# A change to a kernel

A Trainium2 kernel in raw Bass. Each change is traced through the code before it is run; then its result is given, and at the end why.

## The kernel

This version passes the check below.

~~~python
import concourse.bass as bass
from concourse import mybir
from contextlib import ExitStack
def build(nc, dense_ctx, ids, tables, W_top1, b_top1, W_top2, b_top2, W_top3,
          W0, b0, W1, b1, W2, b2, out):
    f32 = mybir.dt.float32
    f32r = mybir.dt.float32r
    i32 = mybir.dt.int32
    ALU = mybir.AluOpType
    ACT = mybir.ActivationFunctionType
    AX = mybir.AxisListType
    BATCH, F = ids.shape
    D = tables[0].shape[1]
    ND = dense_ctx.shape[1]
    O = W0.shape[0]
    H = O // 2
    P = 128
    NBLK = BATCH // P
    DS = 8
    SPB = D // DS
    NSUP = NBLK * SPB
    W = DS * P
    HW = W // 2
    QW = W // 4
    OFF = (0, 0, F // 2, F // 2)
    FAR = (3, 7, 11, 15)
    NX, NH = 4, 4
    TURN = 4
    T1, T2 = W_top1.shape[1], W_top2.shape[1]
    M1, M2 = T1 // P, T2 // P
    L1 = [(i, t) for i in range(NX) for t in range(NH)]
    L0 = [0, None, 1, 2, 3]
    N0, N1 = len(L0), len(L1)
    STEP = N1 + N0
    PLAIN, CUT = 0, 1
    CUTS = (1, 4, 7, 10, 13, 19)
    FOLD = N1 + L0.index(None)
    KIND = [CUT if p in CUTS or p == FOLD else PLAIN for p in range(STEP)]
    RING = [4, 4]
    NRAW = 2
    assert all(SPB * KIND.count(k) % RING[k] == 0 for k in (PLAIN, CUT))
    assert SPB * KIND.count(CUT) % NRAW == 0
    GRP = 2
    PE_IN, DVE_IN, HI_IN = 4, 6, 6
    AFTER = {PE_IN: [0], PE_IN + 1: [1]}
    def runs(n, f):
        start = 0
        for p in range(1, n + 1):
            if p == n or any(b != a + 1 for a, b in zip(f(p - 1), f(p))):
                yield start, p - start
                start = p
    def x_row(i, p):
        b, r = divmod(p, 32)
        return (r + OFF[b] + (FAR[b] if i is None else i)) % F
    def PIECES(t):
        k = TURN * t
        return [(0, k, P - 16), (P - 16, P - 16 + k, 16 - k), (P - k, 0, k)]
    NPIECES = 3 * (NH - 1)
    NARR = 1 + 3 + sum(1 for i in L0 if i is not None for b in range(4) for _ in
                       runs(32, lambda r: (x_row(i, 32 * b + r), x_row(None, 32 * b + r)))) \
        + sum(1 for i, t in L1 for _ in runs(P, lambda p: (x_row(i, p), (p + TURN * t) % H)))
    ctx = ExitStack()
    with ctx:
        def sb(name, shape, dt=f32):
            return ctx.enter_context(nc.sbuf_tensor(name, shape, dt))
        def ps(name, shape):
            return ctx.enter_context(nc.psum_tensor(name, shape, f32))
        def sem(name):
            return ctx.enter_context(nc.semaphore(name))
        ids_all = sb("ids_all", [P, NBLK * F], i32)
        ids_cur = sb("ids_cur", [P, F], i32)
        dense_all = sb("dense_all", [P, NBLK * ND])
        e_gather = sb("e_gather", [P, F * D])
        e_work = sb("e_work", [P, D, P])
        dense_work = sb("dense_work", [P, 32])
        xs = sb("xs", [P, 2, NX, W])
        y_arr = sb("y_arr", [P, W])
        xm = sb("xm", [P, W])
        xq = sb("xq", [P, 4, QW])
        hs = sb("hs", [P, 2, NH, W])
        plain = sb("plain", [P, RING[PLAIN], W])
        raw = sb("raw", [P, NRAW, W])
        high = sb("high", [P, RING[CUT], W], f32r)
        low = sb("low", [P, RING[CUT], W], f32r)
        direct = sb("direct", [P, W])
        dsum = sb("dsum", [P, 2, P])
        z1h = sb("z1h", [P, HW])
        v2 = sb("v2", [P, QW])
        r2 = sb("r2", [P, QW])
        acc2 = sb("acc2", [P, QW])
        zs = sb("zs", [P, BATCH])
        zsx = sb("zsx", [64, BATCH])
        NPL, NCU = KIND.count(PLAIN), KIND.count(CUT)
        w_plain = sb("w_plain", [P, NPL, O])
        w_high = sb("w_high", [P, NCU, O], f32r)
        w_low = sb("w_low", [P, NCU, O], f32r)
        w2q = sb("w2q", [P, 2, P])
        wt1a = sb("wt1a", [P, T1])
        wt1b = sb("wt1b", [64, T1])
        wt2 = sb("wt2", [P, M1, T2])
        wt3 = sb("wt3", [P, M2])
        b0c = sb("b0c", [P, 1])
        b1c = sb("b1c", [P, 1])
        b2c = sb("b2c", [4, 1])
        bt1 = sb("bt1", [P, M1])
        bt2 = sb("bt2", [P, M2])
        ident = sb("ident", [P, P])
        sel4 = sb("sel4", [P, 4])
        stage = hs[:, :, :, :].rearrange("p a b c -> p (a b c)")
        w0s = stage[:, 0:F * F]
        w1s = stage[:, F * F:F * F + H * F]
        w1p = stage[:, F * F + H * F:F * F + 2 * H * F]
        w0p = stage[:, F * F + 2 * H * F:F * F + 2 * H * F + N0 * P]
        h1 = stage[:, 0:M1 * HW].rearrange("p (m c) -> p m c", m=M1)
        h2 = stage[:, M1 * HW:(M1 + M2) * HW].rearrange("p (m c) -> p m c", m=M2)
        y = stage[0:1, (M1 + M2) * HW:(M1 + M2) * HW + BATCH]
        Z0 = ps("Z0", [P, W])
        Z1 = ps("Z1", [P, W])
        TP = ps("TP", [P, 2 * HW])
        G = ps("G", [P, HW])
        S = ps("S", [P, HW])
        ids_in = sem("ids_in")
        w_in = sem("w_in")
        small_in = sem("small_in")
        const_ready = sem("const_ready")
        pool_step = sem("pool_step")
        gathered = sem("gathered")
        pool_held = sem("pool_held")
        sp_held = sem("sp_held")
        e_ready = sem("e_ready")
        w_arranged = sem("w_arranged")
        w_turned = sem("w_turned")
        w_cut = sem("w_cut")
        w_ready = sem("w_ready")
        t_done = sem("t_done")
        t_evac = sem("t_evac")
        dense_ready = sem("dense_ready")
        plain_done = sem("plain_done")
        raw_done = sem("raw_done")
        high_done = sem("high_done")
        low_done = sem("low_done")
        used = [sem("plain_used"), sem("cut_used")]
        h_ready = sem("h_ready")
        d0_ready = sem("d0_ready")
        y_in = sem("y_in")
        x_in = [None] + [sem(f"x_in{i}") for i in range(1, NX)]
        h_in = [sem("h_in0"), sem("h_in1")]
        z1h_ready = sem("z1h_ready")
        d1_ready = sem("d1_ready")
        summed = sem("summed")
        zs_low = sem("zs_low")
        zs_high = sem("zs_high")
        g_done = sem("g_done")
        v_done = sem("v_done")
        s_done = sem("s_done")
        r_ready = sem("r_ready")
        r_free = sem("r_free")
        zs_ready = sem("zs_ready")
        top1_done = sem("top1_done")
        h1_ready = sem("h1_ready")
        top2_done = sem("top2_done")
        h2_ready = sem("h2_ready")
        top3_done = sem("top3_done")
        y_ready = sem("y_ready")
        y_out = sem("y_out")
        def count(kind, n, s, last, p):
            return n * (SPB * KIND.count(kind)) + fixed(kind, s, last, p)
        def fixed(kind, s, last, p):
            l0 = KIND[N1:].count(kind)
            return 2 * l0 + s * KIND.count(kind) + KIND[:p].count(kind) \
                - (l0 if last and s == SPB - 1 else 0)
        def window(s, last, into):
            yield from ((s, p) for p in range(into, STEP if more(s, last) else N1))
            if not (last and s == SPB - 1):
                yield from ((s + 1, p) for p in range(into))
        def more(s, last):
            return not (last and s + 2 >= SPB)
        block = ctx.enter_context(nc.Block())
        @block.sync
        def _(sp):
            sp.dma_start(ids_all[:, :].rearrange("p (n f) -> p n f", f=F),
                         ids.rearrange("(n p) f -> p n f", p=P)).then_inc(ids_in, 16)
            sp.dma_start(w0s, W0).then_inc(w_in, 16)
            sp.dma_start(w1s[0:H, :], W1[H:O, :]).then_inc(w_in, 16)
            sp.dma_start(w1s[H:O, :], W1[0:H, :]).then_inc(w_in, 16)
            loads = [
                (dense_all[:, :].rearrange("p (n f) -> p n f", f=ND),
                 dense_ctx.rearrange("(n p) f -> p n f", p=P)),
                (b0c[:, :], b0.rearrange("(p a) -> p a", a=1)),
                (b1c[0:H, :], b1[H:O].rearrange("(p a) -> p a", a=1)),
                (b1c[H:O, :], b1[0:H].rearrange("(p a) -> p a", a=1)),
                (b2c[:, :], b2.rearrange("(p a) -> p a", a=1).to_broadcast([4, 1])),
                (wt1a[0:H, :], W_top1[H:2 * H, :]),
                (wt1a[H:O, :], W_top1[0:H, :]),
                (wt2[:, :, :], W_top2.rearrange("(k p) n -> p k n", p=P)),
                (wt3[:, :], W_top3.rearrange("(k p) a -> p (k a)", p=P)),
                (bt1[:, :], b_top1.rearrange("(k p) -> p k", p=P)),
                (bt2[:, :], b_top2.rearrange("(k p) -> p k", p=P)),
            ]
            for dst, src in loads:
                sp.dma_start(dst, src, allow_slow_non_contiguous=dst.shape[-1] < 8)\
                    .then_inc(small_in, 16)
            sp.wait_ge(const_ready, 3)
            w2v = W2.rearrange("a (h m) -> (a h) m", m=F)
            for q in range(4):
                half, c = divmod(q, 2)
                for at, n in runs(F, lambda r: (x_row(0, 32 * q + r),)):
                    m = x_row(0, 32 * q + at)
                    sp.dma_start(w2q[half * H:(half + 1) * H, c, 32 * q + at:32 * q + at + n],
                                 w2v[:, m:m + n]).then_inc(small_in, 16)
            sp.dma_start(wt1b[0:ND, :], W_top1[2 * H + 1:2 * H + 1 + ND, :]).then_inc(small_in, 16)
            sp.dma_start(wt1b[32:36, :], W_top1[2 * H:2 * H + 1, :].to_broadcast([4, T1])).then_inc(small_in, 16)
            def wait(semaphore, value):
                sp.wait_ge(semaphore, value)
                sp.sem_inc(sp_held, 1)
            def spread_x(slot, m, y_used, x_used):
                x0 = xs[:, slot, 0, :]
                wait(t_evac, m * GRP + GRP)
                y_used()
                for b in range(4):
                    src = 64 * (b // 2) + FAR[b]
                    sp.dma_start(y_arr[32 * b:32 * b + 32, :], x0[src:src + 32, :]).then_inc(y_in, 16)
                for half in range(2):
                    sp.dma_start(xm[64 * half:64 * half + 64, :], x0[64 - 64 * half:128 - 64 * half, :])\
                        .then_inc(y_in, 16)
                for i in range(1, NX):
                    x_used(i)
                    for b in range(4):
                        src = 64 * (b // 2) + i
                        sp.dma_start(xs[32 * b:32 * b + 32, slot, i, :], x0[src:src + 32, :])\
                            .then_inc(x_in[i], 16)
            def spread_h(slot, m):
                wait(h_ready, m * 2 + 2)
                for t in range(1, NH):
                    for dst, src, n in PIECES(t):
                        sp.dma_start(hs[dst:dst + n, slot, t, :], hs[src:src + n, slot, 0, :])\
                            .then_inc(h_in[slot], 16)
            for m in range(2):
                def y_used():
                    if m:
                        sp.wait_ge(plain_done, KIND[N1:].count(PLAIN))
                        sp.wait_ge(raw_done, KIND[N1:].count(CUT))
                spread_x(m, m, y_used, lambda i: None)
                spread_h(m, m)
            def one_block(n, last):
                for s in range(SPB):
                    if not more(s, last):
                        continue
                    def products(p):
                        wait(plain_done, count(PLAIN, n, s, last, p))
                        wait(raw_done, count(CUT, n, s, last, p))
                    spread_x(s % 2, n * SPB + (s + 2), lambda: products(0),
                             lambda i: products(NH * (i + 1)))
                    spread_h(s % 2, n * SPB + (s + 2))
            with sp.Fori(0, NBLK - 1) as n:
                one_block(n, False)
            one_block(NBLK - 1, True)
            sp.wait_ge(y_ready, BATCH // HW)
            sp.dma_start(out.rearrange("b a -> a b"), y).then_inc(y_out, 16)
            sp.wait_ge(y_out, 16)
        NSMALL = (13 + 6) * 16
        READY = 4
        @block.gpsimd
        def _(pool):
            pool.sem_inc(r_free, 1)
            def held():
                pool.sem_inc(pool_held, 1)
            def gather(m, fields):
                held()
                for f in fields:
                    nc.gpsimd.indirect_dma_start(
                        e_gather[:, f * D:(f + 1) * D], None, tables[f],
                        bass.IndirectOffsetOnAxis(ids_cur[:, f:f + 1], 0)).then_inc(gathered, 16)
                pool.wait_ge(gathered, m * (16 * F) + 16 * (fields[-1] + 1))
            nc.gpsimd.memset(wt1b[:, :], 0.0).then_inc(const_ready, 1)
            nc.gpsimd.memset(w2q[:, :, :], 0.0).then_inc(const_ready, 1)
            nc.gpsimd.memset(dense_work[:, :], 0.0).then_inc(const_ready, 1)
            pool.wait_ge(ids_in, 16)
            nc.gpsimd.tensor_copy(ids_cur[:, :], ids_all[:, 0:F]).then_inc(pool_step, 1)
            pool.wait_ge(pool_step, 1)
            gather(0, range(F))
            nc.gpsimd.memset(ident[:, :], 0.0).then_inc(pool_step, 1)
            pool.wait_ge(pool_step, 2)
            nc.gpsimd.affine_select(out=ident[:, :], in_=ident[:, :], compare_op=ALU.not_equal,
                                    fill=1.0, base=0, pattern=[[-1, P]], channel_multiplier=1)\
                .then_inc(const_ready, 1)
            nc.gpsimd.memset(zsx[:, :], 0.0).then_inc(const_ready, 1)
            nc.gpsimd.memset(sel4[:, :], 0.0).then_inc(pool_step, 1)
            pool.wait_ge(pool_step, 3)
            for q in range(4):
                nc.gpsimd.memset(sel4[32 * q:32 * q + 32, q:q + 1], 1.0).then_inc(const_ready, 1)
            eg = e_gather[:, :].rearrange("p (f d) -> p d f", d=D)
            def arrange(m):
                for half, first, to in ((0, 0, 0), (1, F // 2, 0), (1, 0, F // 2)):
                    n = F - first if half == 0 else F // 2
                    dst = e_work[:, :, 64 * half:64 * half + 64].rearrange("p d (b r) -> p d b r", b=2)
                    src = eg[:, :, first:first + n].unsqueeze(2).to_broadcast([P, D, 2, n])
                    nc.gpsimd.tensor_copy(dst[:, :, :, to:to + n], src).then_inc(e_ready, 1)
                nc.gpsimd.tensor_copy(dense_work[:, 0:ND], dense_all[:, bass.ds(m * ND, ND)])\
                    .then_inc(e_ready, 1)
                pool.wait_ge(e_ready, m * READY + READY)
            def fetch_ids(m, at):
                nc.gpsimd.tensor_copy(ids_cur[:, :], ids_all[:, bass.ds(m * F, F)])\
                    .then_inc(pool_step, 1)
                at += 1
                pool.wait_ge(pool_step, at)
                return at
            pool.wait_ge(const_ready, 9)
            pool.wait_ge(small_in, NSMALL)
            arrange(0)
            at = fetch_ids(1, 3)
            gather(1, range(F))
            BEGUN = at
            lo, hi = slice(0, H), slice(H, O)
            def add_direct(rows, count, slot, m, s):
                dst, src = zs[rows, bass.ds(m * P, P)], dsum[rows, slot, :]
                held()
                if s == 0:
                    nc.gpsimd.tensor_copy(dst, src).then_inc(count, 1)
                else:
                    nc.gpsimd.tensor_tensor(dst, dst, src, ALU.add).then_inc(count, 1)
                pool.wait_ge(count, m * SPB + (s + 1))
            def add_both(n, s, last):
                pool.wait_ge(summed, n * SPB + (s + 3))
                add_direct(lo, zs_low, s % 2, n, s)
                if more(s, last):
                    add_direct(hi, zs_high, s % 2, n + (s + 2) // SPB, (s + 2) % SPB)
            def add_layer2(n, s):
                rows = slice(32, 36)
                pool.wait_ge(r_ready, n * SPB + (s + 1))
                if s == 0:
                    held()
                    nc.gpsimd.tensor_copy(acc2[rows, :], r2[rows, :]).then_inc(r_free, 1)
                else:
                    nc.gpsimd.tensor_tensor(acc2[rows, :], acc2[rows, :], r2[rows, :], ALU.add)\
                        .then_inc(r_free, 1)
                pool.wait_ge(r_free, n * SPB + (1 + s + 1))
                if s == SPB - 1:
                    held()
                    nc.gpsimd.tensor_tensor(zsx[rows, bass.ds(n * P, P)], acc2[rows, 0:P],
                                            acc2[rows, P:2 * P], ALU.add).then_inc(zs_ready, 1)
                    pool.wait_ge(zs_ready, n + 1)
            BLOCK = 1
            SPREAD = {1: range(0, 8), 2: range(8, 20), 3: range(20, F)}
            def one_block(n, at, copy, fetch, last):
                for s in range(SPB):
                    if s == 1 and copy:
                        pool.wait_ge(t_done, n * (SPB * GRP) + SPB * GRP)
                        held()
                        arrange(n + 1)
                    if s == 1 and fetch:
                        at = fetch_ids(n + 2, at)
                    if fetch and s in SPREAD:
                        gather(n + 2, SPREAD[s])
                    add_both(n, s, last)
                    add_layer2(n, s)
                return at
            for g in range(2):
                pool.wait_ge(summed, g + 1)
                add_direct(hi, zs_high, g, 0, g)
            with pool.Fori(0, NBLK - 2) as n:
                one_block(n, n * BLOCK + BEGUN, True, True, False)
            at = one_block(NBLK - 2, (NBLK - 2) * BLOCK + BEGUN, True, False, False)
            one_block(NBLK - 1, at, False, False, True)
        @block.scalar
        def _(act):
            def evac_t(slot, q, gi, n_dense):
                act.wait_ge(t_done, gi + (q + 1))
                if q == 0 and n_dense is not None:
                    nc.scalar.activation(zsx[0:ND, bass.ds(n_dense * P, P)],
                                         S[32:32 + ND, QW:QW + P], ACT.Copy).then_inc(dense_ready, 1)
                for c in range(2):
                    rows = slice(32 * (2 * q + c), 32 * (2 * q + c) + 32)
                    nc.scalar.activation(xq[rows, slot, :],
                                         TP[rows, q * HW + c * QW:q * HW + (c + 1) * QW], ACT.Copy)
                half = slice(q * HW, (q + 1) * HW)
                nc.scalar.activation(xs[:, slot % 2, 0, half], TP[:, half], ACT.Copy)\
                    .then_inc(t_evac, 1)
            def evac_z0(slot, g, tiles, sums):
                act.wait_ge(used[KIND[-1]], tiles + RING[KIND[-1]])
                for part in range(2):
                    nc.scalar.activation(hs[part * H:(part + 1) * H, slot, 0, :], Z0[0:H, :], ACT.Relu,
                                         bias=b0c[0:H, :]).then_inc(h_ready, 1)
                if sums is not None:
                    act.wait_ge(summed, sums)
                nc.scalar.activation(direct[H:O, :], Z0[H:O, :], ACT.Relu,
                                     bias=b0c[H:O, :]).then_inc(d0_ready, 1)
            def high_part(n_before, fix):
                act.wait_ge(raw_done, n_before + (fix + 1))
                act.wait_ge(used[CUT], n_before + (fix + 1))
                nc.scalar.activation(high[:, fix % RING[CUT], :], raw[:, fix % NRAW, :], ACT.Copy)\
                    .then_inc(high_done, 1)
            def high_parts(n, last, tiles):
                for s, p in tiles:
                    if KIND[p] == CUT:
                        high_part(n * (SPB * KIND.count(CUT)), fixed(CUT, s, last, p))
            act.sem_inc(z1h_ready, 1)
            act.wait_ge(small_in, NSMALL)
            act.wait_ge(const_ready, 9)
            l0 = [KIND[N1:].count(k) for k in (PLAIN, CUT)]
            for g in range(2):
                for q in range(GRP):
                    evac_t(g, q, g * GRP, 0 if g == 0 else None)
                for c in range(l0[CUT]):
                    high_part(0, g * l0[CUT] + c)
                evac_z0(g, g, (g + 1) * l0[KIND[-1]], 1 if g else None)
            high_parts(0, False, [(0, p) for p in range(HI_IN)])
            def one_block(n, last):
                for s in range(SPB):
                    g = n * SPB + s
                    tiles = list(window(s, last, HI_IN))
                    lead = HI_IN - PE_IN
                    for p in range(PE_IN, N1):
                        if tiles and (more(s, last) or p + lead < N1):
                            high_parts(n, last, [tiles.pop(0)])
                        for q in AFTER.get(p, []) if more(s, last) else []:
                            if q == 0:
                                for kind, done in ((PLAIN, plain_done), (CUT, raw_done)):
                                    act.wait_ge(done, count(kind, n, s, last, NH))
                            evac_t((s + 2) % 4, q, n * (SPB * GRP) + (s + 2) * GRP,
                                   n + 1 if s + 2 == SPB else None)
                    act.wait_ge(used[KIND[N1 - 1]],
                                count(KIND[N1 - 1], n, s, last, N1) + RING[KIND[N1 - 1]])
                    act.wait_ge(summed, n * SPB + (s + 2))
                    nc.scalar.activation(direct[0:H, :], Z1[0:H, :], ACT.Relu,
                                         bias=b1c[0:H, :]).then_inc(d1_ready, 1)
                    for half in range(2):
                        last_half = nc.scalar.activation(
                            z1h[half * H:(half + 1) * H, :], Z1[H:O, half * HW:(half + 1) * HW],
                            ACT.Relu, bias=b1c[H:O, :])
                    last_half.then_inc(z1h_ready, 1)
                    high_parts(n, last, tiles[:-lead] if more(s, last) else [])
                    if more(s, last):
                        evac_z0(s % 2, n * SPB + (s + 2), count(KIND[-1], n, s, last, STEP),
                                n * SPB + (s + 2))
                        tiles = tiles[-lead:]
                    high_parts(n, last, tiles)
                    act.wait_ge(s_done, g + 1)
                    act.wait_ge(r_free, g + 1)
                    nc.scalar.activation(r2[32:36, :], S[0:4, 0:QW], ACT.Relu,
                                         bias=b2c[:, :]).then_inc(r_ready, 1)
            with act.Fori(0, NBLK - 1) as n:
                one_block(n, False)
            one_block(NBLK - 1, True)
            with act.Fori(0, BATCH // HW) as c:
                for m in range(M1):
                    act.wait_ge(top1_done, c * M1 + (m + 1))
                    src = (Z0, Z1)[m // 2][:, m % 2 * HW:(m % 2 + 1) * HW]
                    nc.scalar.activation(h1[:, m, :], src, ACT.Relu, bias=bt1[:, m:m + 1])\
                        .then_inc(h1_ready, 1)
                for m in range(M2):
                    act.wait_ge(top2_done, c * M2 + (m + 1))
                    nc.scalar.activation(h2[:, m, :], TP[:, m * HW:(m + 1) * HW], ACT.Relu,
                                         bias=bt2[:, m:m + 1]).then_inc(h2_ready, 1)
                act.wait_ge(top3_done, c + 1)
                nc.scalar.activation(y[:, bass.ds(c * HW, HW)], G[0:1, :], ACT.Copy).then_inc(y_ready, 1)
        @block.vector
        def _(dve):
            dve.wait_ge(w_in, 3 * 16)
            narranged = 0
            nc.vector.memset(w0p, 0.0).then_inc(w_arranged, 1)
            dve.wait_ge(w_arranged, 1)
            narranged += 1
            def diagonal(w, a, b, n):
                at = a * F + b
                return w[:, at:at + (F + 1) * (n - 1) + 1:F + 1]
            for t, i in enumerate(L0):
                if i is None:
                    pieces = [(32 * b, F // 2, 0, F // 2) for b in range(3)]
                else:
                    pieces = [(p, n, x_row(i, p), x_row(None, p)) for b in range(4) for p, n in
                              ((32 * b + p, n) for p, n in
                               runs(32, lambda r: (x_row(i, 32 * b + r), x_row(None, 32 * b + r))))]
                for p, n, a, b in pieces:
                    dst = w0p[:, t * P + p:t * P + p + n]
                    if a == b:
                        nc.vector.tensor_copy(dst, diagonal(w0s, a, b, n)).then_inc(w_arranged, 1)
                    else:
                        nc.vector.tensor_tensor(dst, diagonal(w0s, a, b, n), diagonal(w0s, b, a, n),
                                                ALU.add).then_inc(w_arranged, 1)
            for tile, (i, t) in enumerate(L1):
                for p, n in runs(P, lambda p: (x_row(i, p), (p + TURN * t) % H)):
                    nc.vector.tensor_copy(w1p[:, tile * P + p:tile * P + p + n],
                                          diagonal(w1s, (p + TURN * t) % H, x_row(i, p), n))\
                        .then_inc(w_arranged, 1)
            dve.wait_ge(w_turned, 2)
            turned = [(Z1, TP)[p // 8][:, p % 8 * O:(p % 8 + 1) * O] for p in range(N1)] \
                + [Z0[:, t * O:(t + 1) * O] for t in range(N0)]
            at = [0, 0]
            parts = []
            for kind, src in zip(KIND, turned):
                if kind == PLAIN:
                    nc.vector.tensor_copy(w_plain[:, at[PLAIN], :], src).then_inc(w_ready, 1)
                else:
                    nc.vector.tensor_copy(w_high[:, at[CUT], :], src).then_inc(w_cut, 1)
                    parts.append(src)
                at[kind] += 1
            dve.wait_ge(w_cut, NCU)
            for k, src in enumerate(parts):
                nc.vector.tensor_tensor(w_low[:, k, :], src, w_high[:, k, :].bitcast(f32),
                                        ALU.subtract).then_inc(w_ready, 1)
            dve.wait_ge(w_ready, NPL + NCU)
            fold = KIND[:FOLD].count(CUT)
            nc.vector.tensor_copy(w_high[32:64, fold, :], w_low[32:64, fold, :].bitcast(f32))\
                .then_inc(w_ready, 1)
            waiting = []
            def low_part():
                for n_before, fix, fold in waiting:
                    dve.wait_ge(high_done, n_before + (fix + 1))
                    rows = slice(64, P) if fold else slice(0, P)
                    part = high[rows, fix % RING[CUT], :]
                    dst = part if fold else low[:, fix % RING[CUT], :]
                    nc.vector.tensor_tensor(dst, raw[rows, fix % NRAW, :], part.bitcast(f32),
                                            ALU.subtract).then_inc(low_done, 1)
                waiting.clear()
            def product(kind, n_before, fix, in0, in1, fold=False):
                if kind == PLAIN:
                    dve.wait_ge(used[PLAIN], n_before + (fix + 1))
                    nc.vector.tensor_tensor(plain[:, fix % RING[PLAIN], :], in0, in1, ALU.mult)\
                        .then_inc(plain_done, 1)
                    low_part()
                else:
                    nc.vector.tensor_tensor(raw[:, fix % NRAW, :], in0, in1, ALU.mult)\
                        .then_inc(raw_done, 1)
                    low_part()
                    waiting.append((n_before, fix, fold))
            def layer0(slot, t, n_before, fix, m):
                i = L0[t]
                if t == 0:
                    dve.wait_ge(y_in, m * (16 * 6) + 16 * 6)
                elif i is not None:
                    dve.wait_ge(x_in[i], m * (16 * 4) + 16 * 4)
                product(KIND[N1 + t], n_before, fix, xs[:, slot, i or 0, :],
                        xm[:, :] if i is None else y_arr[:, :], i is None)
            def sum_direct(rows, slot):
                nc.vector.tensor_reduce(dsum[rows, slot, :],
                                        direct[rows, :].rearrange("p (d b) -> p b d", b=P),
                                        AX.X, ALU.add).then_inc(summed, 1)
            def tiles_of(n, last, tiles):
                for s, p in tiles:
                    n_before, fix = n * (SPB * KIND.count(KIND[p])), fixed(KIND[p], s, last, p)
                    if p >= N1:
                        layer0(s % 2, p - N1, n_before, fix, n * SPB + (s + 2))
                        continue
                    if p == 0:
                        per = 16 * NPIECES
                        dve.wait_ge(h_in[s % 2], n * (per * SPB // 2) + per * (s // 2 + 1))
                    i, t = L1[p]
                    product(KIND[p], n_before, fix, xs[:, s % 2, i, :], hs[:, s % 2, t, :])
            for g in range(2):
                for t in range(N0):
                    kind = KIND[N1 + t]
                    layer0(g, t, 0, g * KIND[N1:].count(kind) + KIND[N1:N1 + t].count(kind), g)
                dve.wait_ge(d0_ready, g + 1)
                sum_direct(slice(H, O), g)
            tiles_of(0, False, [(0, p) for p in range(DVE_IN)])
            low_part()
            def one_block(n, last):
                for s in range(SPB):
                    tiles_of(n, last, window(s, last, DVE_IN))
                    low_part()
                    dve.wait_ge(g_done, n * SPB + (s + 1))
                    nc.vector.tensor_tensor(v2[:, :], G[:, 0:QW], xq[:, s, :], ALU.mult)\
                        .then_inc(v_done, 1)
                    dve.wait_ge(d1_ready, n * SPB + (s + 1))
                    if more(s, last):
                        dve.wait_ge(d0_ready, n * SPB + (s + 3))
                        dve.wait_ge(zs_high, n * SPB + (s + 1))
                        sum_direct(slice(0, O), s % 2)
                    else:
                        dve.wait_ge(zs_low, n * SPB + (s - 1))
                        sum_direct(slice(0, H), s % 2)
            with dve.Fori(0, NBLK - 1) as n:
                one_block(n, False)
            one_block(NBLK - 1, True)
        @block.tensor
        def _(pe):
            for kind in (PLAIN, CUT):
                pe.sem_inc(used[kind], RING[kind])
            pe.wait_ge(const_ready, 9)
            pe.wait_ge(w_arranged, NARR)
            for t in range(N0):
                last = nc.tensor.transpose(Z0[:, t * O:(t + 1) * O], w0p[:, t * P:(t + 1) * P],
                                           ident[:, :])
            last.then_inc(w_turned, 1)
            for t in range(N1):
                bank = (Z1, TP)[t // 8]
                last = nc.tensor.transpose(bank[:, t % 8 * O:(t % 8 + 1) * O], w1p[:, t * P:(t + 1) * P],
                                           ident[:, :])
            last.then_inc(w_turned, 1)
            def turn(s, q):
                if s == 0 and q == 0:
                    nc.tensor.matmul(S[32:64, QW:QW + P], dense_work[:, :], ident[:, :],
                                     start=True, stop=True)
                for e in range(4):
                    last = nc.tensor.transpose(TP[:, q * HW + e * P:q * HW + (e + 1) * P],
                                               e_work[:, DS * s + 4 * q + e, :], ident[:, :])
                last.then_inc(t_done, 1)
            def tile(n_before, fix, p):
                Z, first, end = (Z1, 0, N1) if p < N1 else (Z0, N1, STEP)
                kind = KIND[p]
                w = KIND[:p].count(kind)
                slot = fix % RING[kind]
                if kind == PLAIN:
                    passes = [(w_plain, plain, plain_done)]
                elif p == FOLD:
                    passes = [(w_high, high, low_done)]
                else:
                    passes = [(w_high, high, high_done), (w_low, high, None), (w_high, low, low_done)]
                for k, (wt, features, done) in enumerate(passes):
                    if done is not None:
                        pe.wait_ge(done, n_before + (fix + 1))
                    for b in range(2):
                        cols = slice(b * HW, (b + 1) * HW)
                        last = nc.tensor.matmul(Z[:, cols], wt[:, w, :], features[:, slot, cols],
                                                start=(p == first and k == 0),
                                                stop=(p == end - 1 and k == len(passes) - 1))
                last.then_inc(used[kind], 1)
            pe.wait_ge(w_ready, NPL + NCU + 1)
            pe.wait_ge(e_ready, READY)
            for g in range(2):
                for q in range(GRP):
                    if g:
                        pe.wait_ge(t_evac, q + 1)
                    turn(g, q)
                if g:
                    pe.wait_ge(d0_ready, g)
                for t in range(N0):
                    kind = KIND[N1 + t]
                    tile(0, g * KIND[N1:].count(kind) + KIND[N1:N1 + t].count(kind), N1 + t)
            def layer2_products(n, s):
                pe.wait_ge(z1h_ready, n * SPB + (s + 2))
                for c in range(2):
                    last = nc.tensor.matmul(G[:, 0:QW], w2q[:, c, :], z1h[:, c * QW:(c + 1) * QW],
                                            start=(c == 0), stop=(c == 1))
                last.then_inc(g_done, 1)
            def tile_of(n, s, last, p):
                if p == 0:
                    pe.wait_ge(z1h_ready, n * SPB + (s + 1))
                if p == N1:
                    pe.wait_ge(d0_ready, n * SPB + (s + 2))
                tile(n * (SPB * KIND.count(KIND[p])), fixed(KIND[p], s, last, p), p)
            for p in range(PE_IN):
                tile_of(0, 0, False, p)
            def one_block(n, last):
                for s in range(SPB):
                    after = (s, N1 + 1) if more(s, last) else (s + 1, 1)
                    for here, p in window(s, last, PE_IN):
                        tile_of(n, here, last, p)
                        for q in AFTER.get(p, []) if here == s and more(s, last) else []:
                            if q == 0 and s + 2 == SPB:
                                pe.wait_ge(e_ready, n * READY + 2 * READY)
                            pe.wait_ge(t_evac, n * (SPB * GRP) + (s + 1) * GRP + (q + 1))
                            turn((s + 2) % SPB, q)
                        if (here, p) == after:
                            layer2_products(n, s)
                    if last and s == SPB - 1:
                        layer2_products(n, s)
                    pe.wait_ge(v_done, n * SPB + (s + 1))
                    nc.tensor.matmul(S[0:4, 0:QW], sel4[:, :], v2[:, :], start=True, stop=True)\
                        .then_inc(s_done, 1)
            with pe.Fori(0, NBLK - 1) as n:
                one_block(n, False)
            one_block(NBLK - 1, True)
            pe.wait_ge(zs_ready, NBLK)
            pe.wait_ge(zs_low, NSUP)
            pe.wait_ge(zs_high, NSUP)
            pe.wait_ge(dense_ready, NBLK)
            pe.wait_ge(z1h_ready, NSUP + 1)
            with pe.Fori(0, BATCH // HW) as c:
                for m in range(M1):
                    dst = (Z0, Z1)[m // 2][:, m % 2 * HW:(m % 2 + 1) * HW]
                    nc.tensor.matmul(dst, wt1a[:, m * P:(m + 1) * P], zs[:, bass.ds(c * HW, HW)],
                                     start=True, stop=False)
                    nc.tensor.matmul(dst, wt1b[:, m * P:(m + 1) * P], zsx[:, bass.ds(c * HW, HW)],
                                     start=False, stop=True).then_inc(top1_done, 1)
                for k in range(M1):
                    pe.wait_ge(h1_ready, c * M1 + (k + 1))
                    for m in range(M2):
                        last = nc.tensor.matmul(TP[:, m * HW:(m + 1) * HW], wt2[:, k, m * P:(m + 1) * P],
                                                h1[:, k, :], start=(k == 0), stop=(k == M1 - 1))
                        if k == M1 - 1:
                            last.then_inc(top2_done, 1)
                for k in range(M2):
                    pe.wait_ge(h2_ready, c * M2 + (k + 1))
                    last = nc.tensor.matmul(G[0:1, :], wt3[:, k:k + 1], h2[:, k, :],
                                            start=(k == 0), stop=(k == M2 - 1))
                last.then_inc(top3_done, 1)
_INS = (["dense_ctx", "ids"] + [f"tbl_{f}" for f in range(32)]
        + ["W_top1", "b_top1", "W_top2", "b_top2", "W_top3"]
        + [f"L0_rec_{w}" for w in ("W0", "b0", "W1", "b1", "W2", "b2")])
def kernel(**inputs):
    import numpy as _np
    import concourse.bacc as _bacc
    from concourse import mybir as _mybir
    from concourse.bass_utils import run_bass_kernel_spmd as _run
    nc = _bacc.Bacc("TRN2", target_bir_lowering=False, num_devices=1)
    arrays, aps = {}, {}
    for name in _INS:
        a = _np.ascontiguousarray(inputs[name])
        arrays[f"in_{name}"] = a
        aps[name] = nc.dram_tensor(f"in_{name}", a.shape, _mybir.dt.from_np(a.dtype), kind="ExternalInput").ap()
    batch = inputs["ids"].shape[0]
    out = nc.dram_tensor("out_y", (batch, 1), _mybir.dt.float32, kind="ExternalOutput").ap()
    build(nc, aps["dense_ctx"], aps["ids"], [aps[f"tbl_{f}"] for f in range(32)],
          *[aps[name] for name in _INS[34:]], out)
    r = _run(nc, [arrays], core_ids=[0])
    return r.results[0]["out_y"]
~~~

## The check

Each version is built for the chip and then run in the instruction-level simulator with its race detector on. The run must end, and the outputs must be finite and agree with the reference within bounds. A version can fail by a data race, a semaphore race, a deadlock, NaN or inf, wrong values, a read of memory that it has not written, or a refusal by the build. The simulator fills memory that was never written with NaN and refuses most reads of bytes that still belong to an earlier tile.

## Change 1, to the kernel above

~~~diff
--- before.py
+++ after.py
@@ -33,7 +33,7 @@
     N0, N1 = len(L0), len(L1)
     STEP = N1 + N0
     PLAIN, CUT = 0, 1
-    CUTS = (1, 4, 7, 10, 13, 19)
+    CUTS = (1, 3, 6, 9, 12, 15)
     FOLD = N1 + L0.index(None)
     KIND = [CUT if p in CUTS or p == FOLD else PLAIN for p in range(STEP)]
     RING = [4, 4]
@@ -120,9 +120,12 @@
         G = ps("G", [P, HW])
         S = ps("S", [P, HW])
         ids_in = sem("ids_in")
+        dense_in = sem("dense_in")
         w_in = sem("w_in")
         small_in = sem("small_in")
         const_ready = sem("const_ready")
+        ident_ready = sem("ident_ready")
+        cleared = sem("cleared")
         pool_step = sem("pool_step")
         gathered = sem("gathered")
         pool_held = sem("pool_held")
@@ -143,7 +146,7 @@
         h_ready = sem("h_ready")
         d0_ready = sem("d0_ready")
         y_in = sem("y_in")
-        x_in = [None] + [sem(f"x_in{i}") for i in range(1, NX)]
+        x_in = [[None] + [sem(f"x_in{slot}_{i}") for i in range(1, NX)] for slot in range(2)]
         h_in = [sem("h_in0"), sem("h_in1")]
         z1h_ready = sem("z1h_ready")
         d1_ready = sem("d1_ready")
@@ -175,17 +178,23 @@
                 yield from ((s + 1, p) for p in range(into))
         def more(s, last):
             return not (last and s + 2 >= SPB)
+        def arrangement(sup):
+            src = e_gather[:, :].rearrange("p (f d) -> p d f", d=D)[:, sup * DS:(sup + 1) * DS, :]
+            dst = e_work[:, sup * DS:(sup + 1) * DS, :].rearrange("p d (h b r) -> p d h b r", h=2, b=2)
+            for half, first, to, n in ((0, 0, 0, F), (1, F // 2, 0, F // 2), (1, 0, F // 2, F // 2)):
+                yield (dst[:, :, half, :, to:to + n],
+                       src[:, :, first:first + n].unsqueeze(2).to_broadcast([P, DS, 2, n]))
         block = ctx.enter_context(nc.Block())
         @block.sync
         def _(sp):
             sp.dma_start(ids_all[:, :].rearrange("p (n f) -> p n f", f=F),
                          ids.rearrange("(n p) f -> p n f", p=P)).then_inc(ids_in, 16)
+            sp.dma_start(dense_all[:, :].rearrange("p (n f) -> p n f", f=ND),
+                         dense_ctx.rearrange("(n p) f -> p n f", p=P)).then_inc(dense_in, 16)
             sp.dma_start(w0s, W0).then_inc(w_in, 16)
             sp.dma_start(w1s[0:H, :], W1[H:O, :]).then_inc(w_in, 16)
             sp.dma_start(w1s[H:O, :], W1[0:H, :]).then_inc(w_in, 16)
             loads = [
-                (dense_all[:, :].rearrange("p (n f) -> p n f", f=ND),
-                 dense_ctx.rearrange("(n p) f -> p n f", p=P)),
                 (b0c[:, :], b0.rearrange("(p a) -> p a", a=1)),
                 (b1c[0:H, :], b1[H:O].rearrange("(p a) -> p a", a=1)),
                 (b1c[H:O, :], b1[0:H].rearrange("(p a) -> p a", a=1)),
@@ -213,34 +222,36 @@
             def wait(semaphore, value):
                 sp.wait_ge(semaphore, value)
                 sp.sem_inc(sp_held, 1)
-            def spread_x(slot, m, y_used, x_used):
+            def spread_y(slot, m, used):
                 x0 = xs[:, slot, 0, :]
                 wait(t_evac, m * GRP + GRP)
-                y_used()
+                used()
                 for b in range(4):
                     src = 64 * (b // 2) + FAR[b]
                     sp.dma_start(y_arr[32 * b:32 * b + 32, :], x0[src:src + 32, :]).then_inc(y_in, 16)
                 for half in range(2):
                     sp.dma_start(xm[64 * half:64 * half + 64, :], x0[64 - 64 * half:128 - 64 * half, :])\
                         .then_inc(y_in, 16)
+            def spread_x(slot, m, used):
+                wait(t_evac, m * GRP + GRP)
                 for i in range(1, NX):
-                    x_used(i)
+                    used(i)
                     for b in range(4):
                         src = 64 * (b // 2) + i
-                        sp.dma_start(xs[32 * b:32 * b + 32, slot, i, :], x0[src:src + 32, :])\
-                            .then_inc(x_in[i], 16)
+                        sp.dma_start(xs[32 * b:32 * b + 32, slot, i, :],
+                                     xs[src:src + 32, slot, 0, :]).then_inc(x_in[slot][i], 16)
             def spread_h(slot, m):
                 wait(h_ready, m * 2 + 2)
                 for t in range(1, NH):
                     for dst, src, n in PIECES(t):
                         sp.dma_start(hs[dst:dst + n, slot, t, :], hs[src:src + n, slot, 0, :])\
                             .then_inc(h_in[slot], 16)
+            spread_y(0, 0, lambda: None)
+            spread_x(0, 0, lambda i: None)
+            spread_x(1, 1, lambda i: None)
+            l0 = [KIND[N1:].count(k) for k in (PLAIN, CUT)]
+            spread_y(1, 1, lambda: (sp.wait_ge(plain_done, l0[PLAIN]), sp.wait_ge(raw_done, l0[CUT])))
             for m in range(2):
-                def y_used():
-                    if m:
-                        sp.wait_ge(plain_done, KIND[N1:].count(PLAIN))
-                        sp.wait_ge(raw_done, KIND[N1:].count(CUT))
-                spread_x(m, m, y_used, lambda i: None)
                 spread_h(m, m)
             def one_block(n, last):
                 for s in range(SPB):
@@ -249,8 +260,8 @@
                     def products(p):
                         wait(plain_done, count(PLAIN, n, s, last, p))
                         wait(raw_done, count(CUT, n, s, last, p))
-                    spread_x(s % 2, n * SPB + (s + 2), lambda: products(0),
-                             lambda i: products(NH * (i + 1)))
+                    spread_y(s % 2, n * SPB + (s + 2), lambda: products(0))
+                    spread_x(s % 2, n * SPB + (s + 2), lambda i: products(NH * (i + 1)))
                     spread_h(s % 2, n * SPB + (s + 2))
             with sp.Fori(0, NBLK - 1) as n:
                 one_block(n, False)
@@ -258,8 +269,8 @@
             sp.wait_ge(y_ready, BATCH // HW)
             sp.dma_start(out.rearrange("b a -> a b"), y).then_inc(y_out, 16)
             sp.wait_ge(y_out, 16)
-        NSMALL = (13 + 6) * 16
-        READY = 4
+        NSMALL = (12 + 6) * 16
+        READY = 3 * SPB + 1
         @block.gpsimd
         def _(pool):
             pool.sem_inc(r_free, 1)
@@ -275,27 +286,19 @@
             nc.gpsimd.memset(wt1b[:, :], 0.0).then_inc(const_ready, 1)
             nc.gpsimd.memset(w2q[:, :, :], 0.0).then_inc(const_ready, 1)
             nc.gpsimd.memset(dense_work[:, :], 0.0).then_inc(const_ready, 1)
+            nc.gpsimd.memset(ident[:, :], 0.0).then_inc(pool_step, 1)
+            pool.wait_ge(pool_step, 1)
+            nc.gpsimd.affine_select(out=ident[:, :], in_=ident[:, :], compare_op=ALU.not_equal,
+                                    fill=1.0, base=0, pattern=[[-1, P]], channel_multiplier=1)\
+                .then_inc(ident_ready, 1)
             pool.wait_ge(ids_in, 16)
             nc.gpsimd.tensor_copy(ids_cur[:, :], ids_all[:, 0:F]).then_inc(pool_step, 1)
-            pool.wait_ge(pool_step, 1)
+            pool.wait_ge(pool_step, 2)
             gather(0, range(F))
-            nc.gpsimd.memset(ident[:, :], 0.0).then_inc(pool_step, 1)
-            pool.wait_ge(pool_step, 2)
-            nc.gpsimd.affine_select(out=ident[:, :], in_=ident[:, :], compare_op=ALU.not_equal,
-                                    fill=1.0, base=0, pattern=[[-1, P]], channel_multiplier=1)\
-                .then_inc(const_ready, 1)
-            nc.gpsimd.memset(zsx[:, :], 0.0).then_inc(const_ready, 1)
-            nc.gpsimd.memset(sel4[:, :], 0.0).then_inc(pool_step, 1)
-            pool.wait_ge(pool_step, 3)
-            for q in range(4):
-                nc.gpsimd.memset(sel4[32 * q:32 * q + 32, q:q + 1], 1.0).then_inc(const_ready, 1)
-            eg = e_gather[:, :].rearrange("p (f d) -> p d f", d=D)
             def arrange(m):
-                for half, first, to in ((0, 0, 0), (1, F // 2, 0), (1, 0, F // 2)):
-                    n = F - first if half == 0 else F // 2
-                    dst = e_work[:, :, 64 * half:64 * half + 64].rearrange("p d (b r) -> p d b r", b=2)
-                    src = eg[:, :, first:first + n].unsqueeze(2).to_broadcast([P, D, 2, n])
-                    nc.gpsimd.tensor_copy(dst[:, :, :, to:to + n], src).then_inc(e_ready, 1)
+                for sup in range(SPB):
+                    for dst, src in arrangement(sup):
+                        nc.gpsimd.tensor_copy(dst, src).then_inc(e_ready, 1)
                 nc.gpsimd.tensor_copy(dense_work[:, 0:ND], dense_all[:, bass.ds(m * ND, ND)])\
                     .then_inc(e_ready, 1)
                 pool.wait_ge(e_ready, m * READY + READY)
@@ -305,10 +308,8 @@
                 at += 1
                 pool.wait_ge(pool_step, at)
                 return at
-            pool.wait_ge(const_ready, 9)
-            pool.wait_ge(small_in, NSMALL)
-            arrange(0)
-            at = fetch_ids(1, 3)
+            at = fetch_ids(1, 2)
+            pool.wait_ge(e_ready, READY)
             gather(1, range(F))
             BEGUN = at
             lo, hi = slice(0, H), slice(H, O)
@@ -395,12 +396,16 @@
                     if KIND[p] == CUT:
                         high_part(n * (SPB * KIND.count(CUT)), fixed(CUT, s, last, p))
             act.sem_inc(z1h_ready, 1)
+            act.wait_ge(dense_in, 16)
+            act.wait_ge(const_ready, 3)
+            nc.scalar.activation(dense_work[:, 0:ND], dense_all[:, 0:ND], ACT.Copy).then_inc(e_ready, 1)
             act.wait_ge(small_in, NSMALL)
-            act.wait_ge(const_ready, 9)
+            act.wait_ge(cleared, 6)
             l0 = [KIND[N1:].count(k) for k in (PLAIN, CUT)]
             for g in range(2):
                 for q in range(GRP):
                     evac_t(g, q, g * GRP, 0 if g == 0 else None)
+            for g in range(2):
                 for c in range(l0[CUT]):
                     high_part(0, g * l0[CUT] + c)
                 evac_z0(g, g, (g + 1) * l0[KIND[-1]], 1 if g else None)
@@ -456,6 +461,11 @@
                 nc.scalar.activation(y[:, bass.ds(c * HW, HW)], G[0:1, :], ACT.Copy).then_inc(y_ready, 1)
         @block.vector
         def _(dve):
+            nc.vector.memset(zsx[:, :], 0.0).then_inc(cleared, 1)
+            nc.vector.memset(sel4[:, :], 0.0).then_inc(cleared, 1)
+            dve.wait_ge(cleared, 2)
+            for q in range(4):
+                nc.vector.memset(sel4[32 * q:32 * q + 32, q:q + 1], 1.0).then_inc(cleared, 1)
             dve.wait_ge(w_in, 3 * 16)
             narranged = 0
             nc.vector.memset(w0p, 0.0).then_inc(w_arranged, 1)
@@ -503,6 +513,11 @@
             fold = KIND[:FOLD].count(CUT)
             nc.vector.tensor_copy(w_high[32:64, fold, :], w_low[32:64, fold, :].bitcast(f32))\
                 .then_inc(w_ready, 1)
+            dve.wait_ge(gathered, 16 * F)
+            dve.wait_ge(e_ready, 1)
+            for sup in range(SPB):
+                for dst, src in arrangement(sup):
+                    nc.vector.tensor_copy(dst, src).then_inc(e_ready, 1)
             waiting = []
             def low_part():
                 for n_before, fix, fold in waiting:
@@ -524,12 +539,12 @@
                         .then_inc(raw_done, 1)
                     low_part()
                     waiting.append((n_before, fix, fold))
-            def layer0(slot, t, n_before, fix, m):
+            def layer0(slot, t, n_before, fix, m, nth):
                 i = L0[t]
                 if t == 0:
                     dve.wait_ge(y_in, m * (16 * 6) + 16 * 6)
                 elif i is not None:
-                    dve.wait_ge(x_in[i], m * (16 * 4) + 16 * 4)
+                    dve.wait_ge(x_in[slot][i], nth * (16 * 4) + 16 * 4)
                 product(KIND[N1 + t], n_before, fix, xs[:, slot, i or 0, :],
                         xm[:, :] if i is None else y_arr[:, :], i is None)
             def sum_direct(rows, slot):
@@ -540,7 +555,8 @@
                 for s, p in tiles:
                     n_before, fix = n * (SPB * KIND.count(KIND[p])), fixed(KIND[p], s, last, p)
                     if p >= N1:
-                        layer0(s % 2, p - N1, n_before, fix, n * SPB + (s + 2))
+                        layer0(s % 2, p - N1, n_before, fix, n * SPB + (s + 2),
+                               n * (SPB // 2) + (s + 2) // 2)
                         continue
                     if p == 0:
                         per = 16 * NPIECES
@@ -550,7 +566,7 @@
             for g in range(2):
                 for t in range(N0):
                     kind = KIND[N1 + t]
-                    layer0(g, t, 0, g * KIND[N1:].count(kind) + KIND[N1:N1 + t].count(kind), g)
+                    layer0(g, t, 0, g * KIND[N1:].count(kind) + KIND[N1:N1 + t].count(kind), g, 0)
                 dve.wait_ge(d0_ready, g + 1)
                 sum_direct(slice(H, O), g)
             tiles_of(0, False, [(0, p) for p in range(DVE_IN)])
@@ -577,7 +593,7 @@
         def _(pe):
             for kind in (PLAIN, CUT):
                 pe.sem_inc(used[kind], RING[kind])
-            pe.wait_ge(const_ready, 9)
+            pe.wait_ge(ident_ready, 1)
             pe.wait_ge(w_arranged, NARR)
             for t in range(N0):
                 last = nc.tensor.transpose(Z0[:, t * O:(t + 1) * O], w0p[:, t * P:(t + 1) * P],
@@ -617,12 +633,15 @@
                                                 stop=(p == end - 1 and k == len(passes) - 1))
                 last.then_inc(used[kind], 1)
             pe.wait_ge(w_ready, NPL + NCU + 1)
-            pe.wait_ge(e_ready, READY)
             for g in range(2):
+                pe.wait_ge(e_ready, 1 + 3 * (g + 1))
                 for q in range(GRP):
                     if g:
                         pe.wait_ge(t_evac, q + 1)
                     turn(g, q)
+            pe.wait_ge(small_in, NSMALL)
+            pe.wait_ge(cleared, 6)
+            for g in range(2):
                 if g:
                     pe.wait_ge(d0_ready, g)
                 for t in range(N0):
@@ -662,12 +681,13 @@
             with pe.Fori(0, NBLK - 1) as n:
                 one_block(n, False)
             one_block(NBLK - 1, True)
-            pe.wait_ge(zs_ready, NBLK)
-            pe.wait_ge(zs_low, NSUP)
-            pe.wait_ge(zs_high, NSUP)
-            pe.wait_ge(dense_ready, NBLK)
             pe.wait_ge(z1h_ready, NSUP + 1)
             with pe.Fori(0, BATCH // HW) as c:
+                per = HW // P
+                pe.wait_ge(zs_ready, c * per + per)
+                pe.wait_ge(zs_low, c * (per * SPB) + per * SPB)
+                pe.wait_ge(zs_high, c * (per * SPB) + per * SPB)
+                pe.wait_ge(dense_ready, c * per + per)
                 for m in range(M1):
                     dst = (Z0, Z1)[m // 2][:, m % 2 * HW:(m % 2 + 1) * HW]
                     nc.tensor.matmul(dst, wt1a[:, m * P:(m + 1) * P], zs[:, bass.ds(c * HW, HW)],
~~~

### Trace

1. Hunks in order.
- `CUTS` becomes (1,3,6,9,12,15): `KIND`, `fixed`, `count`, w_* indices.
- New semaphores `dense_in`, `ident_ready`, `cleared`; `x_in` split by slot.
- New helper `arrangement(sup)` over `e_gather`, `e_work`.
- SP: `dense_all` load gets its own semaphore; `spread_x` splits into `spread_y`/`spread_x`; startup is y0, x0, x1, y1, h0, h1.
- `NSMALL` = 18*16, `READY` = 13.
- Pool: `ident` first, no `zsx`/`sel4` memsets, no `arrange(0)`, `fetch_ids(1, 2)`, waits dropped.
- ACT: writes `dense_work` for block 0; all four `evac_t` before the layer-0 parts.
- DVE: clears `zsx`/`sel4`, does the first arrangement, waits `x_in[slot][i]`.
- PE: `ident_ready`, e_ready 4 and 7, both turns first, top waits moved into the loop.

2. Shapes: `SPREAD` and `xq` fit SPB=4 with D=32, F=32, H=64, N1=16, N0=5, STEP=21. FOLD is 17. CUT is {1,3,6,9,12,15,17}: 7, so PLAIN is 14. 28%4, 56%4 and 28%2 are all 0, so the asserts hold. Layer 0 now has 1 CUT and 4 PLAIN. Weight arrays keep 14 and 7 entries; the fold weight has index 6 in both `fold` and `KIND[:p].count`.

3. Tile 15 is now CUT and closes Z1. Is `stop` right? Yes: `p == end - 1 and k == len(passes) - 1` gives k=2. ACT waits `used[KIND[N1 - 1]]` at `count(CUT,...,N1)+4`, which counts tile 15 itself, and PE matmuls complete in order. Has ACT made high part 15 first? With `more`, 12 trips (p=4..15) pop tiles 6..17. Without it, pops occur for p≤13, ten of them: tiles 6..15. Both contain 15.

4. Can the low part of tile 15 stall? It is issued in the product of p=16, behind `y_in` for s+2. That needs t_evac from turns after PE tiles 4 and 5, and products before (s,0), none of them behind tile 15. Product 16 needs plain tile 10 used. In the last block at s=2 the low part is issued in (3,0), needing plain 10 used; at s=3 the trailing `low_part()` issues it. No cycle.

5. Tiles (s+1,1) and (s+1,3) are both CUT before `evac_z0`. After 12 pops the remaining list is 18,19,20,0..5; `[:-2]` includes 1 and 3. Part 3 needs cut tile 12 of s used. DVE product 4 then needs plain tile 19 used, and product 5 needs tile 20. PE gets there: layer2 after 17 needs z1h, already written by ACT. PE tile (s+1,3) needs the low part in DVE product 4; its predecessor on ACT is already issued. It proceeds.

6. `raw` has two slots. Writing fix reuses fix-2, whose `low_part` waited `high_done`, so ACT has read it. For 15/17 and 1/3 a plain product lies between and flushes the waiting list. Reuse of `high`/`low` follows `used[CUT] >= fix+1`. In the last block `fixed` subtracts l0=1 CUT and 4 PLAIN at s=3, matching the omitted layer 0 of s=2.

7. ACT overwrites `xs` item 0 after plain and raw counts up to NH=4; raw now counts tiles 1 and 3, plain 0 and 2. All four readers are covered. The copying DMAs out of item 0 were awaited through `x_in`/`y_in` before those products.

8. `x_in`: m=4n+s+2 on slot s%2 is its (m//2)th use; the code passes 2n+(s+2)//2. s=0:1, s=1:1, s=2:2, s=3:2; all equal m//2 at n=0. Startup passes 0. Each slot's next DMAs wait for products of the previous round, so increments do not mix with an open wait.

9. `spread_y(1,1)` reuses `y_arr` and `xm`: it waits plain_done≥4, raw_done≥1, exactly layer 0 of g=0. It sits before `spread_h(0)`; does DVE need h earlier? DVE does g=0, g=1, and only then p=0, so no. t_evac≥4 for `spread_x(1,1)` needs only ACT's first four evacuations and PE's turns, both now ahead of layer 0.

10. Small loads: 10 list entries, wt1b 2, w2q runs 1+1+2+2=6, total 18 = NSMALL/16. The dense load loses its slow flag, which depended on ND<8; ND's value is not printed, and the last dimension is contiguous anyway.

11. e_ready: ACT adds 1 after `dense_in` and const_ready 3. DVE waits 1 and gathered≥512, then adds 12. PE at 4 and 7 therefore has sups 0 and 1. Do turns of sups 2 and 3 in block 0 read unordered bytes, since no e_ready wait precedes them? PE has first waited `plain_done`, incremented by DVE products after all 12 copies on a FIFO queue. That orders them. Later rounds: Pool adds 12+1=13, and PE waits 13n+26.

12. Does `gather(1)` overwrite `e_gather` during DVE's read? Pool waits `e_ready, READY` first. `fetch_ids(1,2)` follows gather 0's full wait. pool_step: ident 1, ids 2, fetch 3; BEGUN=3, block n waits n+4. Consistent.

13. Lost waits. Pool reads `dense_all` behind e_ready 13, whose ACT share followed `dense_in`. `w2q`/`wt1b` clears reach PE via const_ready, SP and `small_in`. `sel4`/`zsx` clears: ACT and PE wait `cleared` 6 (1+1+4), and Pool's zsx rows follow `r_ready`. No wait for const_ready 9 remains; Pool gives 3.

14. New operands: the DVE copies have three free dimensions, [8,2,n], SBUF to SBUF, fp32, stride-0 only on the source. The split covers halves as before: 32, then 16 at 0, and 16 at 16. The ACT copy is SBUF to SBUF. PE's `turn(1,q)` reuses TP after t_evac q+1.

15. Top loop: per=4; chunk 0 reads columns 0..511, blocks 0..3: zs_ready 4, zs_low and zs_high 16, dense_ready 4. Pool waits each add in order, so counts name blocks. Pool may still write later blocks, at other columns. `h1` aliases `hs`, but PE has consumed every product and ACT is past its own blocks. `z1h_ready` NSUP+1 still covers the Z1 read, and the last Z0 read lies earlier on ACT. G was released by v_done. The last chunk waits the old totals.

16. Weighing: no fault was found. The riskiest accesses are PE's reads of e_work sups 2 and 3, closed by `pe.wait_ge(done, n_before + (fix + 1))` on products queued behind the copies, and the early top chunks, closed by the per-chunk waits. The CUT count is unchanged, so precision should stay similar. The forecast is a pass.

Verdict before the run: it passes the check (chance of passing: 88 in 100).

### Result

The version passed the check.

## Why change 1 passed

A near version failed with a semaphore race:

~~~text
SemaphoreRace: SP (I-100) increments semaphore 128:x_in1 from 64 to 80 and is not ordered after DVE (I-1868)'s wait for it >= 64, which can be met by SP (I-86) (incremented it to 16), SP (I-87) (incremented it to 32), SP (I-88) (incremented it to 48), SP (I-89) (incremented it to 64) and also by SP (I-87) (incremented it to 32), SP (I-88) (incremented it to 48), SP (I-89) (incremented it to 64) and this update: on hardware the wait may pass after either.
~~~

From that version to this one:

~~~diff
--- before.py
+++ after.py
@@ -147,5 +147,5 @@
         d0_ready = sem("d0_ready")
         y_in = sem("y_in")
-        x_in = [None] + [sem(f"x_in{i}") for i in range(1, NX)]
+        x_in = [[None] + [sem(f"x_in{slot}_{i}") for i in range(1, NX)] for slot in range(2)]
         h_in = [sem("h_in0"), sem("h_in1")]
         z1h_ready = sem("z1h_ready")
@@ -240,5 +240,5 @@
                         src = 64 * (b // 2) + i
                         sp.dma_start(xs[32 * b:32 * b + 32, slot, i, :],
-                                     xs[src:src + 32, slot, 0, :]).then_inc(x_in[i], 16)
+                                     xs[src:src + 32, slot, 0, :]).then_inc(x_in[slot][i], 16)
             def spread_h(slot, m):
                 wait(h_ready, m * 2 + 2)
@@ -540,10 +540,10 @@
                     low_part()
                     waiting.append((n_before, fix, fold))
-            def layer0(slot, t, n_before, fix, m):
+            def layer0(slot, t, n_before, fix, m, nth):
                 i = L0[t]
                 if t == 0:
                     dve.wait_ge(y_in, m * (16 * 6) + 16 * 6)
                 elif i is not None:
-                    dve.wait_ge(x_in[i], m * (16 * 4) + 16 * 4)
+                    dve.wait_ge(x_in[slot][i], nth * (16 * 4) + 16 * 4)
                 product(KIND[N1 + t], n_before, fix, xs[:, slot, i or 0, :],
                         xm[:, :] if i is None else y_arr[:, :], i is None)
@@ -556,5 +556,6 @@
                     n_before, fix = n * (SPB * KIND.count(KIND[p])), fixed(KIND[p], s, last, p)
                     if p >= N1:
-                        layer0(s % 2, p - N1, n_before, fix, n * SPB + (s + 2))
+                        layer0(s % 2, p - N1, n_before, fix, n * SPB + (s + 2),
+                               n * (SPB // 2) + (s + 2) // 2)
                         continue
                     if p == 0:
@@ -566,5 +567,5 @@
                 for t in range(N0):
                     kind = KIND[N1 + t]
-                    layer0(g, t, 0, g * KIND[N1:].count(kind) + KIND[N1:N1 + t].count(kind), g)
+                    layer0(g, t, 0, g * KIND[N1:].count(kind) + KIND[N1:N1 + t].count(kind), g, 0)
                 dve.wait_ge(d0_ready, g + 1)
                 sum_direct(slice(H, O), g)
~~~

The easiest place to break was the startup order on SP. `spread_x(0, 0, ...)` and `spread_x(1, 1, ...)` now run back to back, with only t_evac waits between them, and `spread_y(1, 1, ...)` with its plain_done and raw_done waits comes after both. Before the change, `y_used` stood ahead of the second round's x copies.

With one `x_in[i]` for both slots, the second round's DMAs can be in flight while DVE still waits for 64. The near version's message shows this: the wait `>= 64` can be met by I-86 to I-89, or by I-87, I-88, I-89 and I-100. In the second case I-86's 32 partitions of slot 0 may not have landed. The Trainium skill's DMA page states the same rule: a DMA that a wait does not count must not share the semaphore while it is in flight together with the DMAs that the wait counts, since early completions of the later one fill the count.

Here `.then_inc(x_in[slot][i], 16)` and `dve.wait_ge(x_in[slot][i], nth * (16 * 4) + 16 * 4)` give each slot its own count. The next round on a slot is m+2. Its `used(i)` runs `products(NH * (i + 1))`, which waits for plain and raw products that DVE issues after its layer-0 wait on that slot. `y_in` stays shared safely, because `spread_y(1, 1, ...)` waits plain_done 4 and raw_done 1 first.

On a chip. No chip run of this version is shown, and a pass in the simulator leaves that open.

The trace in hindsight. The forecast was right. Step 8 decided it: "Each slot's next DMAs wait for products of the previous round, so increments do not mix with an open wait." It recounted nth as m//2 correctly, though it did not say that the shared semaphore would fail at startup. Step 9 closed `y_in` through plain_done≥4 and raw_done≥1.

Step 16 called the `e_work` reads and the early top chunks the riskiest and left out the x_in split; the near run shows that split was needed.

Step 3's "ten of them: tiles 6..15" holds on a recount: without `more`, pops need p + 2 < 16, so p=4..13, which is ten pops and takes tiles 6..15.

Step 2 took D=32, F=32, H=64 by inference. The pass settles the risk that step 16 saw in the early top chunks for the simulator only.

To carry over. When DMA rounds for two buffer slots are moved next to each other, check each completion semaphore that both rounds raise: what formerly kept the later round's increments behind the wait on the earlier one or behind the increments which that wait counts, and whether that order still holds.
